# A change to a kernel

A Trainium2 kernel in raw Bass. Each change is traced through the code before it is run; then its result is given, and at the end why.

## The inputs

From the reference program:

~~~python
kernel_name = 'mk_adaln_d2_jaxref_r8_93f8ba'
~~~

The reference program's inputs, by name, type and shape:

~~~text
L0_attn_x: float32 [8, 512, 128]
L0_attn_Wq: float32 [128, 128]
L0_attn_bq: float32 [128]
L0_attn_Wk: float32 [128, 8]
L0_attn_bk: float32 [8]
L0_attn_Wv: float32 [128, 8]
L0_attn_bv: float32 [8]
L0_attn_Wo: float32 [128, 128]
L0_attn_bo: float32 [128]
L0_ffn_wg: float32 [128, 8]
L0_ffn_w1: float32 [8, 128, 512]
L0_ffn_b1: float32 [8, 512]
L0_ffn_w2: float32 [8, 512, 128]
L0_ffn_b2: float32 [8, 128]
L0_c: float32 [8, 128]
L0_wmod: float32 [128, 768]
L1_attn_qkv_w: float32 [384, 128]
L1_attn_temperature: float32 [16, 1, 1]
L1_attn_proj_w: float32 [128, 128]
L1_attn_proj_b: float32 [128]
L1_ffn_wqkv: float32 [2, 128, 1536]
L1_ffn_q_scale: float32 [2, 64]
L1_ffn_k_scale: float32 [2, 64]
L1_ffn_wo: float32 [2, 512, 128]
L1_ffn_ln_g: float32 [2, 128]
L1_ffn_ln_b: float32 [2, 128]
L1_ffn_w1: float32 [2, 128, 682]
L1_ffn_b1: float32 [2, 682]
L1_ffn_w2: float32 [2, 341, 128]
L1_ffn_b2: float32 [2, 128]
L1_c: float32 [8, 128]
L1_wmod: float32 [128, 768]
~~~

## The kernel

This version passes the check below. Parts that the changes do not touch are left out, as marked.

~~~python
import math
from contextlib import ExitStack, contextmanager
import numpy as np
import concourse.bass as bass
from concourse import mybir
F32 = mybir.dt.float32
BF16 = mybir.dt.bfloat16
I32 = mybir.dt.int32
ALU = mybir.AluOpType
ACT = mybir.ActivationFunctionType
AX = mybir.AxisListType
P = 128
B, N, C = 8, 512, 128
NT = B * N
H, D = 16, 8
# ... lines 16 to 24 left out
E, F = 8, 512
CAP = NT * 5 // 4 // E
PAIRS, HD = 4, 64
# ... lines 28 to 34 left out
class Program:
    def __init__(self, nc, ctx, ins):
        self.nc, self.ctx, self.ins, self.sems = nc, ctx, ins, {}
# ... lines 38 to 40 left out
    def sb(self, name, shape, dt=F32):
        self.count += 1
        return self.held[-1].enter_context(self.nc.sbuf_tensor(f"{name}_sb{self.count}", shape, dt))
# ... lines 44 to 49 left out
    def sem(self, name):
        if name not in self.sems:
            self.sems[name] = self.ctx.enter_context(self.nc.semaphore(name))
        return self.sems[name]
    def dram(self, name, shape, dt=F32):
        return self.nc.dram_tensor(name, shape, dt, kind="Internal").ap()
def setup(g):
    nc, ins = g.nc, g.ins
    g.pair = [g.ctx.enter_context(nc.psum_tensor(f"banks{i}", [P, 2, 512], F32)) for i in range(4)]
    g.bank = [g.pair[i // 2][:, i % 2, :] for i in range(8)]
    g.ident = g.sb("ident", [P, P])
# ... lines 61 to 69 left out
    ld, prod = g.sem("setup_loaded"), g.sem("mod_products")
    v, ex = g.sem("setup_vector"), g.sem("exp_of_c")
    with nc.Block() as block:
        @block.sync
        def _(sp):
            for dst, src in ((g.ident[:, :], ins["ident"]), (g.mean_w[:, :], ins["mean_w"]),
                             (g.maskf[:, :, :], ins["masks"]),
                             (cT[:, :, :], ins["cT"]), (wmod[:, :, :], ins["wmod"])):
                sp.dma_start(dst, src).then_inc(ld, 16)
        @block.scalar
        def _(act):
            act.wait_ge(ld, 80)
            act.activation(sil[:, :, :], cT[:, :, :], ACT.Exp, scale=-1.0).then_inc(ex, 1)
        @block.tensor
        def _(pe):
            pe.wait_ge(ld, 80)
            pe.wait_ge(v, 5)
            for layer in range(2):
                for j in range(6):
                    at = 16 * j + 8 * layer
                    mm = pe.matmul(g.bank[0][:, at:at + B], wmod[:, layer, j * C:(j + 1) * C],
                                   sil[:, layer, :], start=(layer + j == 0), stop=True, skip_group_check=True)
            mm.then_inc(prod, 1)
# ... lines 93 to 118 left out
def setup_projection(g):
# ... lines 120 to 147 left out
    g.ns = {n: g.sem("n_" + n) for n in (
        "x_loaded0", "x_loaded1", "mean", "xc", "sq", "var", "veps", "rstd", "spread", "rstd_psum", "xh", "h")}
    g.ps = {n: g.sem("p_" + n) for n in (
# ... lines 151 to 155 left out
        def _(sp):
            for dst, src in ((g.wq[:, :, :, :], g.ins["wqkv"]), (g.pcol[:, 0:5], g.ins["pcol"]),
                             (g.rope[:, :, :], g.ins["rope"]), (g.bv[:, :], g.ins["bv"])):
                sp.dma_start(dst, src).then_inc(s["setup"], 16)
        @block.gpsimd
        def _(pool):
            pool.memset(g.ones_w[:, :], 1.0)
            pool.memset(g.minus_half[:, :], -0.5).then_inc(s["part3"], 2)
            pool.memset(g.vpad[:, :, :, :], 0.0).then_inc(s["v_padded"], 1)
            pool.wait_ge(s["v_padded"], 1)
            pool.memset(g.vpad[:, :, :, D:2 * D], 1.0)
        @block.vector
        def _(dve):
            dve.wait_ge(s["setup"], 64)
            dve.reciprocal(g.pcol[:, 5:6], g.pcol[:, 4:5]).then_inc(s["setup_dve"], 1)
            dve.wait_ge(s["setup_dve"], 1)
            dve.tensor_scalar(g.pcol[:, 5:6], g.pcol[:, 5:6], 1.0 / D, None, ALU.mult)
# ... lines 173 to 201 left out
        mm = pe.matmul(g.bank[1][:, c:c + 1], g.sq[:, c * P:(c + 1) * P], g.mean_w[:, 0:1],
                       start=True, stop=True, skip_group_check=True)
    mm.then_inc(s["var"], 1)
def norm_epsilon(g, dve, m):
# ... lines 206 to 208 left out
    dve.tensor_scalar(g.nvar[:, :], g.bank[1][:, 0:CH], LN_EPS, None, ALU.add).then_inc(s["veps"], 1)
# ... lines 210 to 224 left out
        mm = pe.matmul(g.bank[1][:, c * P:(c + 1) * P], g.nspread[:, c, :], g.ident[:, :],
                       start=True, stop=True, skip_group_check=True)
    mm.then_inc(s["rstd_psum"], 1)
def norm_finish(g, dve, m, slot, scale, shift, col, readers):
# ... lines 229 to 233 left out
    for sem, value in readers:
        dve.wait_ge(sem, value)
# ... lines 236 to 238 left out
def project(g, layer, x):
# ... lines 240 to 244 left out
    with nc.Block() as block:
        @block.sync
        def _(sp):
            def batch(it, slot, last):
                if not isinstance(it, int):
                    sp.wait_ge(g.ns["xc"], it + (base + 1))
                    norm_load(g, sp, it + (base + 2), slot, x[it + (2 - lo)])
                sp.wait_ge(s["v_stored"], it * 17 + 1)
                sp.dma_start(g.v_dram[it].rearrange("c p m -> p c m"),
                             g.vpad[:, :, :, :].rearrange("p c h w -> p c (h w)")).then_inc(s["v_stored"], 16)
                for w in range(2):
                    sp.wait_ge(s["part3"], it * 2 + w + 3)
                    for part in range(PARTS):
                        sp.dma_start(g.qk_dram[it, w, :, part].rearrange("u d h n -> u (d h) n"),
                                     g.parts[:, w, part, :]).then_inc(s["parts_stored"], 16)
            for slot in range(2):
                norm_load(g, sp, lo + base + slot, slot, x[slot])
            paired(sp, lo, hi, batch)
            sp.wait_ge(s["parts_stored"], hi * 2 * PARTS * 16)
            sp.wait_ge(s["v_stored"], hi * 17)
# ... lines 265 to 380 left out
        def _(dve):
            def rotate(it, w, slot):
                dve.wait_ge(s["qk_psum"], it * 4 + 2 * w + 1)
                dve.wait_ge(s["rot"], it * 2)
                dve.scalar_tensor_tensor(out=g.ra[:, w, :], in0=g.bank[2 + 2 * w][:, :],
                                         scalar=g.pcol[:, 2 * w:2 * w + 1], in1=g.rope[:, 0, :],
                                         op0=ALU.add, op1=ALU.mult).then_inc(s["ra"], 1)
                dve.wait_ge(s["qk_psum"], it * 4 + 2 * w + 2)
                dve.scalar_tensor_tensor(out=g.rb[:, w, :], in0=g.bank[3 + 2 * w][:, :],
                                         scalar=g.pcol[:, 2 * w + 1:2 * w + 2], in1=g.rope[:, 1, :],
                                         op0=ALU.add, op1=ALU.mult).then_inc(s["rb"], 1)
# ... lines 392 to 394 left out
                dve.tensor_tensor(g.qk[:, 2 * slot + w, :], g.ra[:, w, :], g.rb[:, w, :], ALU.add).then_inc(s["rot"], 1)
# ... lines 396 to 461 left out
def setup_attention(g):
# ... lines 463 to 483 left out
    g.as_ = {n: g.sem("a_" + n) for n in (
# ... lines 485 to 487 left out
    g.loaded = [g.sem(f"a_loaded{i}") for i in range(UNITS)]
    g.attention_setups += 1
    n_setup = g.attention_setups
    with nc.Block() as block:
        @block.sync
        def _(sp):
            sp.dma_start(g.wo[:, :, :], g.ins["wo"]).then_inc(g.as_["setup"], 16)
            sp.dma_start(g.bo[:, :], g.ins["bo"]).then_inc(g.as_["setup"], 16)
            sp.wait_ge(g.as_["setup"], 32 * n_setup)
        @block.gpsimd
        def _(pool):
            pool.memset(g.K[64:RM, :, :, :], 1.0).then_inc(g.as_["ones_set"], 1)
            pool.wait_ge(g.as_["ones_set"], n_setup)
            pool.memset(g.zero[:, :], 0.0).then_inc(g.as_["zero_set"], 1)
            pool.wait_ge(g.as_["zero_set"], n_setup)
def attend(g, layer, x, x_out):
# ... lines 504 to 522 left out
    with nc.Block() as block:
        @block.sync
        def _(sp):
            def load(i, u, wait_pv=None):
# ... lines 527 to 560 left out
            def batch(i, first, last):
                for q in range(UNITS):
# ... lines 563 to 568 left out
                    if not (first and q == 0):
                        keep(i, q - 1)
                    u = m_unit(q, first, last)
                    if u is not None:
                        move_max(i, u)
                    if q == 0 and not first:
                        pack(i)
                    if q == 3:
                        if not first:
                            store(i)
                        sp.dma_start(g.xres[:, :], x[i - lo]).then_inc(s["x_loaded"], 16)
            for u in range(3):
                load(lo, u)
# ... lines 582 to 589 left out
        def _(pe):
# ... lines 591 to 616 left out
            def b_tile(i, q, k, h):
# ... lines 618 to 624 left out
                elif ring == 0 and (not isinstance(i, int) or i):
# ... lines 626 to 646 left out
            def batch(i, first, last):
                for q in range(UNITS):
                    u, m = a_unit(q, last), m_unit(q, first, last)
                    for k in range(CH):
                        for h in range(UH):
# ... lines 652 to 658 left out
                            elif h == 3 and not (first and q == 0):
                                pv(i, q - 1, CH - 1)
                            if (q, k, h) == (2, 0, 2) and not first:
# ... lines 662 to 671 left out
        def _(act):
            def exp(i, q, k, h):
# ... lines 674 to 676 left out
                if h == 0 and (q or not isinstance(i, int) or i):
# ... lines 678 to 689 left out
            def batch(i, first, last):
                for q in range(UNITS):
                    m = m_unit(q, first, last)
                    for k in range(CH):
                        for h in range(UH):
                            exp(i, q, k, h)
                            if (k, h) == (1, 1) and not (first and q == 0):
# ... lines 697 to 704 left out
        def _(pool):
            def split_max(i, u):
# ... lines 707 to 710 left out
                pool.tensor_tensor(g.mcols[:, :, 0, :], m, g.zero[:, 0:per].rearrange("p (k h) -> p k h", h=UH),
                                   ALU.add).then_inc(s["mpart1"], 1)
# ... lines 713 to 715 left out
                pool.tensor_tensor(g.mcols[:, :, 1, :], g.mres[:, :, :],
                                   g.zero[:, 0:per].rearrange("p (k h) -> p k h", h=UH), ALU.add).then_inc(s["mpart2"], 1)
# ... lines 718 to 720 left out
            def mask_future(i, q, k):
# ... lines 722 to 725 left out
                pool.tensor_tensor(g.seen[:, 0:1], g.zero[:, 0:1], g.zero[:, 0:1], ALU.add)
# ... lines 727 to 733 left out
            def residual(i):
# ... lines 735 to 737 left out
                pool.tensor_tensor(g.xnew[:, :], g.ytmp[:, :], g.xres[:, :], ALU.add).then_inc(s["xnew"], 1)
            def batch(i, first, last):
                for q in range(UNITS):
                    m = m_unit(q, first, last)
                    if m is not None:
                        split_max(i, m)
                    for k in range(CH):
                        if (q, k) == (1, 3) and not first:
# ... lines 746 to 748 left out
                        if (q, k) == (2, 2) and not first:
# ... lines 750 to 756 left out
        def _(dve):
# ... lines 758 to 771 left out
            def output(i):
                gate = g.mod[:, 2, bass.ds(i - 1, 1)] if not isinstance(i, int) else g.mod[:, 2, i - 1:i]
                dve.wait_ge(s["yacc"], i)
                dve.wait_ge(s["xnew"], i - 1)
                dve.tensor_scalar(g.ytmp[:, :], MB[:, :], g.bo[:, layer:layer + 1], gate, ALU.add, ALU.mult)\
                   .then_inc(s["ytmp"], 1)
            def batch(i, first, last):
                for q in range(UNITS):
                    u = a_unit(q, last)
                    for k in range(CH):
                        for h in range(UH):
                            if u is not None:
                                maxima(i, u, k, h)
                            if (q, k, h) == (2, 0, 3) and not first:
                                output(i)
                            if q == 1 and k < 2 and h % 2 == 1 and not first:
# ... lines 788 to 796 left out
def setup_experts(g):
    nc = g.nc
    g.wg = g.sb("wg", [P, E])
    g.route_c = g.sb("route_c", [P, P + 3 * E])
    g.htok = g.sb("htok", [P, NT // P, C])
    g.logits = g.sb("logits", [P, NT // P, E])
# ... lines 803 to 805 left out
    g.gs = {n: g.sem("g_" + n) for n in (
        "setup", "x_loaded", "sq", "turned", "htok", "lpsum", "logits",
        "vec", "counts", "zeros", "zeroed", "scattered", "picked", "pturned", "pscaled", "x2", "x2_stored")}
    s = g.gs
    with nc.Block() as block:
        @block.gpsimd
        def _(pool):
            pool.memset(g.htok[:, :, :], 0.0).then_inc(s["zeros"], 1)
        @block.sync
        def _(sp):
            sp.wait_ge(s["zeros"], 1)
            rows = g.slots.rearrange("(p r) c -> p r c", p=P)
            n = NT // P
            sp.dma_start(rows[:, 0:n, :], g.htok[:, :, :]).then_inc(s["zeroed"], 16)
            sp.dma_start(rows[:, n:, :], g.htok[:, 0:E * CAP // P - n, :]).then_inc(s["zeroed"], 16)
            sp.wait_ge(s["zeroed"], 32)
def gate(g, x):
    nc, s = g.nc, g.gs
    base = B
    with nc.Block() as block:
        @block.sync
        def _(sp):
            def batch(it, slot, last):
                if not isinstance(it, int):
                    sp.wait_ge(g.ns["xc"], it + (base + 1))
                    norm_load(g, sp, it + (base + 2), slot, x[it + 2])
            sp.dma_start(g.wg[:, :], g.ins["wg"]).then_inc(s["setup"], 16)
            sp.dma_start(g.route_c[:, :], g.ins["route_c"]).then_inc(s["setup"], 16)
            for slot in range(2):
                norm_load(g, sp, base + slot, slot, x[slot])
            paired(sp, 0, B, batch)
        @block.tensor
        def _(pe):
            def batch(it, slot, last):
# ... lines 840 to 846 left out
                for c in range(CH):
                    mm = pe.transpose(g.bank[2][:, c * P:(c + 1) * P], g.h[:, c * P:(c + 1) * P], g.ident[:, :])
                mm.then_inc(s["turned"], 1)
                pe.wait_ge(s["logits"], it)
                for c in range(CH):
                    mm = pe.matmul(g.bank[3][:, c * E:(c + 1) * E], g.h[:, c * P:(c + 1) * P], g.wg[:, :],
# ... lines 853 to 859 left out
        def _(act):
            def batch(it, slot, last):
                if not last:
                    norm_square(g, act, it + (base + 1), slot ^ 1)
            norm_square(g, act, base, 0)
            paired(act, 0, B, batch)
        @block.gpsimd
        def _(pool):
            def batch(it, slot, last):
                norm_power(g, pool, it + base)
            paired(pool, 0, B, batch)
        @block.vector
        def _(dve):
            def chunks(tile, it):
                return tile[:, it * CH:(it + 1) * CH, :] if isinstance(it, int) else tile[:, bass.ds(it * CH, CH), :]
            def batch(it, slot, last):
                norm_repeat(g, dve, it + base)
                if not last:
                    norm_center(g, dve, it + (base + 1), slot ^ 1)
                norm_finish(g, dve, it + base, slot, 4, 3, it, [(s["lpsum"], it)])
                if not last:
                    norm_epsilon(g, dve, it + (base + 1))
                dve.wait_ge(s["turned"], it + 1)
                dve.tensor_scalar(chunks(g.htok, it), g.bank[2][:, :].rearrange("p (c n) -> p c n", c=CH),
                                  1.0, None, ALU.mult).then_inc(s["htok"], 1)
                dve.wait_ge(s["lpsum"], it + 1)
                dve.tensor_scalar(chunks(g.logits, it), g.bank[3][:, 0:CH * E].rearrange("p (c n) -> p c n", c=CH),
                                  1.0, None, ALU.mult).then_inc(s["logits"], 1)
            norm_center(g, dve, base, 0)
            norm_epsilon(g, dve, base)
            paired(dve, 0, B, batch)
def route(g):
    nc, s = g.nc, g.gs
    T = NT // P
    big = g.xc[:, 0:T * E].rearrange("p (t e) -> p t e", e=E)
    ex = g.sq[:, 0:T * E].rearrange("p (t e) -> p t e", e=E)
    hot = g.std[:, 0:T * E].rearrange("p (t e) -> p t e", e=E)
    cum = g.xh[:, 0:T * E].rearrange("p (t e) -> p t e", e=E)
    r = g.rstd[:, 0:10 * T].rearrange("p (n t) -> p n t", n=10)
    top, den, pick, pos, keep, slot = (r[:, n, :] for n in range(6))
    tri, rev = g.route_c[:, 0:P], g.route_c[:, P:P + E]
    base, ones = g.route_c[:, P + E:P + 2 * E], g.ones_w[:, 0:T]
    def wide(col):
        return col.unsqueeze(2).broadcast_to([P, T, E])
    def rows(c):
        return c.unsqueeze(1).broadcast_to([P, T, E])
    with nc.Block() as block:
        @block.vector
        def _(dve):
# ... lines 909 to 926 left out
            step(dve.tensor_copy(big, g.bank[5][:, 0:T * E].rearrange("p (t e) -> p t e", e=E)))
            for e in range(E):
                scan = dve.tensor_tensor_scan(ex[:, :, e], ones, big[:, :, e], 0.0, ALU.mult, ALU.add)
                step(scan)
            step(dve.tensor_tensor(ex, ex, big, ALU.subtract))
            step(dve.tensor_tensor(cum, ex, g.bank[4][:, 0:T * E].rearrange("p (t e) -> p t e", e=E), ALU.add))
            step(dve.tensor_tensor(big, cum, hot, ALU.mult))
            step(dve.reduce_sum(pos, big, AX.X))
            step(dve.tensor_scalar(keep, pos, float(CAP), None, ALU.is_le))
# ... lines 936 to 938 left out
            step(dve.scalar_tensor_tensor(out=slot, in0=slot, scalar=-1.0, in1=pos, op0=ALU.add, op1=ALU.add))
            step(dve.tensor_tensor(slot, slot, keep, ALU.mult))
            step(dve.tensor_copy(g.slot_out[:, :], slot))
            step(dve.tensor_scalar(keep, keep, -float(E * CAP), float(E * CAP), ALU.mult, ALU.add))
            step(dve.tensor_tensor(slot, slot, keep, ALU.add))
            step(dve.tensor_copy(g.slot_in[:, :], slot))
            g.route_steps = n
        @block.scalar
        def _(act):
            act.wait_ge(s["vec"], 2)
            act.activation(ex, big, ACT.Exp).then_inc(s["sq"], 1)
        @block.tensor
        def _(pe):
            pe.wait_ge(s["vec"], 10)
            flat = g.std[:, 0:T * E]
            pe.matmul(g.bank[4][:, 0:T * E], tri, flat, start=True, stop=True)
            pe.matmul(g.bank[5][:, 0:T * E], g.ones_w[:, :], flat, start=True, stop=True).then_inc(s["counts"], 1)
    with nc.Block() as block:
        @block.gpsimd
        def _(pool):
            for t in range(T):
                pool.indirect_dma_start(g.slots, bass.IndirectOffsetOnAxis(ap=g.slot_in[:, t:t + 1], axis=0),
# ... lines 961 to 1058 stand in the diff
    with nc.Block() as block:
        @block.gpsimd
        def _(pool):
            for it in range(B):
                if it >= 2:
                    pool.wait_ge(s["picked"], it - 1)
                for t in range(it * CH, (it + 1) * CH):
                    pool.indirect_dma_start(g.htok[:, t, :], None, g.answers,
                                            bass.IndirectOffsetOnAxis(ap=g.slot_out[:, t:t + 1], axis=0))\
                        .then_inc(gathered[it % 2], 16)
        @block.sync
        def _(sp):
            def batch(it, slot, last):
                sp.wait_ge(s["x2"], it)
                sp.dma_start(g.x_in[:, :], x1[it]).then_inc(s["x_loaded"], 16)
                sp.wait_ge(s["x2"], it + 1)
                sp.dma_start(x2[it], g.xh[:, :]).then_inc(s["x2_stored"], 16)
            paired(sp, 0, B, batch)
            sp.wait_ge(s["x2_stored"], B * 16)
        @block.vector
        def _(dve):
            def batch(it, slot, last):
                at, col = slice(it * CH, (it + 1) * CH), slice(it, it + 1)
                if not isinstance(it, int):
                    at, col = bass.ds(it * CH, CH), bass.ds(it, 1)
                dve.wait_ge(gathered[slot], it * (8 * CH) + 8 * CH * (2 - slot))
                dve.wait_ge(s["pturned"], it)
                dve.tensor_tensor(g.xc[:, :].rearrange("p (c n) -> p c n", c=CH), g.htok[:, at, :],
                                  g.gate_w[:, at].unsqueeze(2).broadcast_to([P, CH, C]), ALU.mult)\
# ... lines 1088 to 1090 left out
                dve.tensor_scalar(g.sq[:, :], g.bank[2][:, :], g.mod[:, 5, col], None, ALU.mult)\
# ... lines 1092 to 1095 left out
                dve.tensor_tensor(g.xh[:, :], g.sq[:, :], g.x_in[:, :], ALU.add).then_inc(s["x2"], 1)
            paired(dve, 0, B, batch)
        @block.tensor
        def _(pe):
            with pe.Fori(0, B) as it:
                pe.wait_ge(s["picked"], it + 1)
                pe.wait_ge(s["pscaled"], it)
                for c in range(CH):
                    mm = pe.transpose(g.bank[2][:, c * P:(c + 1) * P], g.xc[:, c * P:(c + 1) * P], g.ident[:, :])
                mm.then_inc(s["pturned"], 1)
def setup_local(g):
    nc = g.nc
    g.lw = g.sb("lw", [P, 2, 3 * INNER])
    g.lwo = g.sb("lwo", [P, 2, PAIRS, C])
    g.lw1 = g.sb("lw1", [P, 2, 2 * HID])
    g.lw2 = g.sb("lw2", [P, 2, HC, C])
# ... lines 1112 to 1114 left out
    g.turn = g.sb("l_turn", [P, 2, 2, 2, CH, HD])
# ... lines 1116 to 1118 left out
    g.xs = g.sb("l_xs", [P, N])
# ... lines 1120 to 1155 left out
    g.ls = {n: g.sem("l_" + n) for n in (
        "setup", "xr_loaded", "xf_loaded", "proj", "sq", "ss", "clip", "inv", "t1", "t2", "tsum", "kn",
        "qk_turned", "qk", "v_psum", "v", "scores", "max", "nbias", "exp", "rsum", "pnorm",
        "turned", "pt", "pv", "o", "wo", "x1", "s2", "mean", "xc", "sq2", "var", "veps", "rstd", "spread", "rstd_psum",
        "xh", "h", "gate_psum", "gate", "gelu", "value_psum", "hidden", "y2", "x2", "final", "stored")}
    g.v_shifted = [g.sem(f"l_v_shifted{c}") for c in range(CH)]
    g.xs_loaded = [g.sem(f"l_xs_loaded{c}") for c in range(CH)]
    s = g.ls
    with nc.Block() as block:
        @block.sync
        def _(sp):
            for dst, src in ((g.lw[:, :, :], g.ins["lw"]), (g.lwo[:, :, :, :], g.ins["lwo"]),
                             (g.lw1[:, :, :], g.ins["lw1"]), (g.lw2[:, :, :, :], g.ins["lw2"]),
                             (g.lcol[:, :, :], g.ins["lcol"]), (g.xpos[:, :, :, :], g.ins["xpos"]),
                             (g.lqk[:, :, :, :], g.ins["lqk"]), (g.bandf[:, :, :], g.ins["band"])):
                sp.dma_start(dst, src).then_inc(s["setup"], 16)
            sp.wait_ge(s["setup"], 8 * 16)
        @block.vector
        def _(dve):
            dve.memset(g.minus_half[:, :, :], -0.5)
            dve.memset(g.graw[:, :, :], 0.0)
            dve.wait_ge(s["setup"], 8 * 16)
            dve.tensor_copy(g.band[:, :, :, :], g.bandf[:, :, :].unsqueeze(2).broadcast_to([P, 2, PAIRS, P]))
            for layer in range(2):
                for w in range(2):
                    dve.tensor_tensor(
                        g.turn[:, layer, w, :, :, :], g.xpos[:, 2 * w:2 * w + 2, :, :],
                        g.lqk[:, layer, 2 * w:2 * w + 2, :].unsqueeze(2).broadcast_to([P, 2, CH, HD]), ALU.mult)
        @block.gpsimd
        def _(pool):
            pool.memset(g.kr[:, :, 0:W], 0.0)
            pool.memset(g.vs[:, 0, :], 0.0)
            pool.memset(g.xs[:, :], 0.0)
            pool.memset(g.s2[:, :], 0.0)
def local_input(g, x, h_out):
    nc, stored = g.nc, g.sem("h_stored")
    base = 3 * B
    with nc.Block() as block:
        @block.sync
        def _(sp):
            def batch(it, slot, last):
                if not isinstance(it, int):
                    sp.wait_ge(g.ns["xc"], it + (base + 1))
                    norm_load(g, sp, it + (base + 2), slot, x[it + 2])
                sp.wait_ge(g.ns["h"], it + (base + 1))
                sp.dma_start(h_out[it], g.h[:, :]).then_inc(stored, 16)
            for slot in range(2):
                norm_load(g, sp, base + slot, slot, x[slot])
            paired(sp, 0, B, batch)
            sp.wait_ge(stored, B * 16)
        @block.tensor
        def _(pe):
            def batch(it, slot, last):
                if not last:
                    norm_mean(g, pe, it + (base + 1), slot ^ 1)
                norm_spread(g, pe, it + base)
                if not last:
                    norm_variance(g, pe, it + (base + 1))
            norm_mean(g, pe, base, 0)
            norm_variance(g, pe, base)
            paired(pe, 0, B, batch)
        @block.scalar
        def _(act):
            def batch(it, slot, last):
                if not last:
                    norm_square(g, act, it + (base + 1), slot ^ 1)
            norm_square(g, act, base, 0)
            paired(act, 0, B, batch)
        @block.gpsimd
        def _(pool):
            def batch(it, slot, last):
                norm_power(g, pool, it + base)
            paired(pool, 0, B, batch)
        @block.vector
        def _(dve):
            def batch(it, slot, last):
                norm_repeat(g, dve, it + base)
                if not last:
                    norm_center(g, dve, it + (base + 1), slot ^ 1)
                norm_finish(g, dve, it + base, slot, 4, 3, it + B, [(stored, it * 16)])
                if not last:
                    norm_epsilon(g, dve, it + (base + 1))
            norm_center(g, dve, base, 0)
            norm_epsilon(g, dve, base)
            paired(dve, 0, B, batch)
def local_layers(g, x_in, x_mid, x_out, x3):
# ... lines 1242 to 1245 left out
    col = lambda layer, n: g.lcol[:, layer, n:n + 1]
    def after(it, per, n):
        return it * per + n if not isinstance(it, int) else max(it * per + n, 0)
    def passes(engine, batch, drain):
        batch(0, 0, 0, 0, 0, False)
        batch(1, 0, 0, 0, 1, False)
        with engine.Fori(2, B - 1) as it:
# ... lines 1253 to 1256 left out
        with engine.Fori(B + 2, 2 * B - 1) as it:
# ... lines 1258 to 1260 left out
    def layer_of(it, new):
        return (0 if it < B else 1) if isinstance(it, int) else new
    def layer_at(it, a, new):
        return layer_of(it, new) if a < CH else new
    with nc.Block() as block:
        @block.sync
        def _(sp):
            def source(b, layer):
                return x_in[b] if layer == 0 else x_mid[b - B]
            def load_xs(b, c, layer):
                if layer == 1:
                    sp.wait_ge(s["stored"], (b - (B - 1)) * 16)
                x, at = source(b, layer), c * P
                lower = 1 if c == 0 else at
                sp.dma_start(g.xs[0:C // 2, at:at + P], x[0:C // 2, at:at + P]).then_inc(g.xs_loaded[c], 16)
                sp.dma_start(g.xs[C // 2:C, lower:at + P], x[C // 2:C, lower - 1:at + P - 1])\
# ... lines 1277 to 1281 left out
            def store(it, layer):
                if layer == 1:
                    sp.wait_ge(s["final"], it - B)
                    sp.dma_start(x_out[it - (1 + B)], g.xo[:, :]).then_inc(s["stored"], 16)
                else:
                    sp.wait_ge(s["x2"], it)
                    sp.dma_start(x_mid[it - 1], g.xo[:, :]).then_inc(s["stored"], 16)
# ... lines 1289 to 1314 left out
            sp.wait_ge(s["stored"], hi * 16)
        @block.tensor
        def _(pe):
            def project(it, a, layer):
# ... lines 1319 to 1322 left out
                if a > 2 or not isinstance(it, int) or it:
                    pe.wait_ge(s["v"], it * CH + a - 2)
                for w in range(2):
                    mm = pe.matmul(QK[:, w, :], g.xs[:, c * P:(c + 1) * P], g.lw[:, layer, w * INNER:(w + 1) * INNER],
                                   start=True, stop=True)
                mm.then_inc(s["proj"], 1)
            def values(it, a, layer, projected):
# ... lines 1330 to 1332 left out
                pe.matmul(VB[:, :], g.xs[:, c * P:(c + 1) * P], g.lw[:, layer, 2 * INNER:3 * INNER],
                          start=True, stop=True).then_inc(s["v_psum"], 1)
            def turn_item(it, a, w):
# ... lines 1336 to 1342 left out
                for p in range(PAIRS):
                    mm = pe.transpose(XB[:, p * P:(p + 1) * P],
                                      src[:, 2 * p:2 * p + 2, :].rearrange("p h d -> p (h d)"), g.ident[:, :])
# ... lines 1346 to 1361 left out
            def turn(it, t, e):
                pe.wait_ge(s["pnorm"], it * 2 * CH + 2 * t + e + 1)
                pe.wait_ge(s["pt"], it * 2 * CH + 2 * t + e)
                for p in range(PAIRS):
                    mm = pe.transpose(TB[:, p * P:(p + 1) * P], g.pn[:, t % 2, e, p, :], g.ident[:, :])
                mm.then_inc(s["turned"], 1)
# ... lines 1368 to 1398 left out
            def spread(it):
                pe.wait_ge(s["spread"], it)
                for c in range(CH):
                    mm = pe.transpose(YB[:, c * P:(c + 1) * P], g.cspread[:, c, :], g.ident[:, :])
# ... lines 1403 to 1409 left out
            def value(it, j, layer):
                w, at = min(P, HID - j * P), j * P
                pe.wait_ge(s["gate"], it * HC)
                pe.wait_ge(s["hidden"], (it - 1) * HC + j)
                pe.matmul(YB[0:w, :], g.lw1[:, layer, at:at + w], g.lh[:, :], start=True, stop=True)\
                  .then_inc(s["value_psum"], 1)
            def narrow(it, layer):
                pe.wait_ge(s["hidden"], it * HC)
                for j in range(HC):
                    w = min(P, HID - j * P)
                    mm = pe.matmul(YB[:, :], g.lw2[0:w, layer, j, :], g.hm[0:w, j, :], start=(j == 0),
                                   stop=(j == HC - 1), skip_group_check=True)
                mm.then_inc(s["y2"], 1)
            def batch(it, new, old, older, age, last):
                for t in range(CH):
                    earlier = age or t
                    ahead = not last or t < 2
                    if earlier:
                        turn(it, t - 1, 0)
# ... lines 1429 to 1439 left out
                    if earlier:
                        turn(it, t - 1, 1)
                    if not last or t < 3:
                        turn_item(it, t + 1, 0)
                    if t == 0 and age > 1:
                        narrow(it - 1, older)
# ... lines 1446 to 1462 left out
            def drain(it, old):
                turn(it, -1, 0)
                turn(it, -1, 1)
                narrow(it - 1, old)
# ... lines 1467 to 1475 left out
                narrow(it, old)
# ... lines 1477 to 1482 left out
        def _(act):
# ... lines 1484 to 1494 left out
            def exps(it, t, e):
                act.wait_ge(s["nbias"], it * CH + t + 1)
                act.wait_ge(s["pnorm"], after(it, 2 * CH, 2 * t + e - 3))
                for p in range(PAIRS):
                    head = 2 * p + e
                    last = act.activation(g.pe_[:, t % 2, e, p, :], SB[:, e, p * P:(p + 1) * P], ACT.Exp,
                                          bias=g.lnb[:, t % 2, e, p:p + 1], scale=g.linv[:, t, 0, head:head + 1],
                                          accum_out=g.lsm[:, t % 2, e, p:p + 1])
                last.then_inc(s["exp"], 1)
            def copy_pt(it, t, e):
                act.wait_ge(s["turned"], it * 2 * CH + 2 * t + e + 1)
# ... lines 1506 to 1518 left out
            def gelu(it):
                act.wait_ge(s["gate"], it * HC)
                act.wait_ge(s["hidden"], (it - 1) * HC)
# ... lines 1522 to 1555 left out
        def _(pool):
            def add_turned(it, a):
# ... lines 1558 to 1562 left out
                pool.tensor_tensor(g.lts[:, :, :, :], g.lt1[:, :, :, :], g.lt2[:, :, :, :], ALU.add)\
# ... lines 1564 to 1570 left out
            def normalise(it, t, e):
# ... lines 1572 to 1574 left out
                pool.wait_ge(s["turned"], after(it, 2 * CH, m - 3))
# ... lines 1576 to 1600 left out
        def _(dve):
            def table(a, layer, k, d, n):
                return g.turn[:, layer, :, k, a % CH, d].unsqueeze(2).broadcast_to([P, 2, NH, n])
# ... lines 1604 to 1652 left out
            def residual(it):
# ... lines 1654 to 1657 left out
                dve.tensor_tensor(g.s2[0:C // 2, :], g.xr[0:C // 2, :], YB[0:C // 2, :], ALU.add)\
                   .then_inc(s["s2"], 1)
                dve.tensor_tensor(g.s2[C // 2:C, 1:N], g.xr[C // 2:C, 0:N - 1], YB[C // 2:C, 0:N - 1], ALU.add)\
                   .then_inc(s["s2"], 1)
                dve.tensor_tensor(g.x1l[:, :], g.xr[:, :], YB[:, :], ALU.add).then_inc(s["x1"], 1)
# ... lines 1663 to 1666 left out
            def epsilon(it):
                dve.wait_ge(s["var"], it)
                dve.wait_ge(s["rstd"], it - 1)
                dve.tensor_scalar(g.cvar[:, :], YB[:, 0:CH], LN_EPS, None, ALU.add).then_inc(s["veps"], 1)
# ... lines 1671 to 1675 left out
            def finish_norm(it, layer):
# ... lines 1677 to 1681 left out
                dve.tensor_scalar(g.lh[:, :], g.cxh[:, :], col(layer, 0), col(layer, 1), ALU.mult, ALU.add)\
                   .then_inc(s["h"], 1)
            def gate(it, j, layer):
# ... lines 1685 to 1687 left out
                dve.tensor_scalar(g.graw[0:w, j, :], YB[0:w, :], g.lcol[0:w, layer, at:at + 1], None, ALU.add)\
                   .then_inc(s["gate"], 1)
            def hidden(it, j, layer):
# ... lines 1691 to 1694 left out
                dve.scalar_tensor_tensor(out=g.hm[0:w, j, :], in0=YB[0:w, :],
                                         scalar=g.lcol[0:w, layer, 3 + j:4 + j], in1=g.gl[0:w, j, :],
                                         op0=ALU.add, op1=ALU.mult).then_inc(s["hidden"], 1)
            def output(it, layer):
                x2 = g.xo if layer == 0 else g.x2l
                dve.wait_ge(s["y2"], it)
                dve.wait_ge(s["stored"], (it - 1) * 16)
                dve.scalar_tensor_tensor(out=x2[:, :], in0=YB[:, :], scalar=col(layer, 2), in1=g.x1l[:, :],
                                         op0=ALU.add, op1=ALU.add).then_inc(s["x2"], 1)
                if layer == 1:
                    at = it - 1
                    scale = g.mod[:, 5, bass.ds(at, 1)] if not isinstance(at, int) else g.mod[:, 5, at:at + 1]
                    dve.wait_ge(s["x2"], it)
                    dve.wait_ge(s["xf_loaded"], (it - B) * 16)
                    dve.scalar_tensor_tensor(out=g.xo[:, :], in0=x2[:, :], scalar=scale, in1=g.xf[:, :],
                                             op0=ALU.mult, op1=ALU.add).then_inc(s["final"], 1)
            def batch(it, new, old, older, age, last):
                for t in range(CH):
# ... lines 1713 to 1715 left out
                    if t == 0 and age > 1:
                        hidden(it - 1, 2, older)
# ... lines 1718 to 1722 left out
                    if t == 3 and age:
                        hidden(it, 0, old)
# ... lines 1725 to 1730 left out
                    if t == 3 and age:
                        hidden(it, 1, old)
# ... lines 1733 to 1749 left out
            def drain(it, old):
                hidden(it - 1, 2, old)
# ... lines 1752 to 1759 left out
                for j in range(HC):
                    hidden(it, j, old)
# ... lines 1762 to 1766 left out
            rotate(0, 1, 0)
            over_norm(0, 0)
            passes(dve, batch, drain)
def build(nc, ins, out):
    with ExitStack() as ctx:
        g = Program(nc, ctx, ins)
        g.qk_dram = g.dram("qk_dram", [2 * B, 2, UNITS, PARTS, D, UH, N], BF16)
        g.v_dram = g.dram("v_dram", [2 * B, CH, P, H * VW])
        g.o_dram = g.dram("o_dram", [2 * B * UNITS, P, N])
        x1, x2, x3, hx, hy = (g.dram(n, [B, P, N]) for n in ("x1", "x2", "x3", "hx", "hy"))
        g.slots = g.dram("slots", [E * CAP, C])
        g.answers = g.dram("answers", [E * CAP, C])
        g.slots_by_expert = g.slots.rearrange("(e s p) c -> e p s c", e=E, p=P)
        g.answers_by_expert = g.answers.rearrange("(e s p) c -> e p s c", e=E, p=P)
        setup(g)
        with g.memory():
            setup_projection(g)
            with g.memory():
                setup_attention(g)
                project(g, 0, ins["xT"])
                attend(g, 0, ins["xT"], x1)
# ... lines 1788 to 1795 stand in the diff
                setup_attention(g)
                project(g, 1, x2)
                attend(g, 1, x2, x3)
            local_input(g, x3, hx)
        with g.memory():
            setup_local(g)
            local_layers(g, hx, hy, out, x3)
def heads_to_partitions(w):
    lead = w.shape[:-1]
    return np.ascontiguousarray(
        np.moveaxis(w.reshape(*lead, UNITS, UH, D), -1, -2).reshape(*lead, C))
def constants():
    i = np.arange(P)
    later = (i[None, :] > i[:, None])
    masks = np.stack([np.where(later, NEG, 0.0), np.where(later.T, NEG, 0.0)], 1).astype(np.float32)
    pos = np.arange(N, dtype=np.float32)
    freqs = (1.0 / np.float32(10000.0) ** (np.arange(0, D, 2, dtype=np.float32) / np.float32(D))).astype(np.float32)
    ang = (pos[:, None] * freqs[None, :]).astype(np.float32)
    cos, sin = np.cos(ang).T, np.sin(ang).T
    c8, s8 = np.concatenate([cos, -cos]), np.concatenate([sin, sin])
    rope = np.stack([heads_to_partitions(np.tile(t, (H, 1)).T).T for t in (c8, s8)], 1).astype(np.float32)
    tri = (i[:, None] <= i[None, :]).astype(np.float32)
    e = np.arange(E, dtype=np.float32)
    route_c = np.concatenate([tri, np.tile(np.concatenate([E - e, e * CAP, np.ones(E)]), (P, 1))], 1)
    half = np.arange(0, HD, 2, dtype=np.float32)
    f = 1.0 / np.float32(10000.0) ** (half / np.float32(HD))
# ... lines 1822 to 1824 left out
    xs = ((half + np.float32(0.4 * HD)) / np.float32(1.4 * HD))[None, :] ** power[:, None]
    xs = np.concatenate([xs, xs], -1)
    sign = np.concatenate([-np.ones(HD // 2), np.ones(HD // 2)])
    xs_q = xs * QK_SCALE
    tables = [np.cos(ang) * xs_q, np.sin(ang) * sign * xs_q, np.cos(ang) / xs, np.sin(ang) * sign / xs]
# ... lines 1830 to 1834 left out
    return {"route_c": route_c.astype(np.float32), "xpos": np.ascontiguousarray(xpos),
            "band": band.astype(np.float32),
            "ident": np.eye(P, dtype=np.float32), "mean_w": np.full((P, P), 1.0 / C, np.float32),
            "masks": masks, "rope": np.ascontiguousarray(rope)}
def layouts(a):
    h2p = heads_to_partitions
    turn = np.r_[D // 2:D, 0:D // 2]
    def turned(w):
        return w.reshape(*w.shape[:-1], H, D)[..., turn].reshape(w.shape)
# ... lines 1844 to 1847 left out
    zero = np.zeros((C, C), np.float32)
    w1 = a["L1_attn_qkv_w"].T
    wqkv = np.stack([
        np.stack([h2p(wq), h2p(turned(wq)), h2p(wk), h2p(turned(wk)), wv, zero], 1),
        np.stack([h2p(w1[:, 0:C]), h2p(w1[:, C:2 * C]), w1[:, 2 * C:3 * C], zero, zero, zero], 1)], 1)
    temp = np.repeat(a["L1_attn_temperature"].reshape(H), D)
    pcol = np.stack([h2p(bq), h2p(turned(bq)), h2p(bk), h2p(turned(bk)), h2p(temp)], 1)
# ... lines 1855 to 1866 left out
    lw2 = np.zeros((P, 2, HC, C), np.float32)
# ... lines 1868 to 1870 left out
    return {
        "wg": a["L0_ffn_wg"], "ew1": a["L0_ffn_w1"],
        "ew2": a["L0_ffn_w2"].reshape(E, F // P, P, C).transpose(0, 2, 1, 3),
        "eb1": a["L0_ffn_b1"].reshape(E, F // P, P).transpose(0, 2, 1),
        "eb2": np.repeat(a["L0_ffn_b2"][:, None, :], P, 1),
        "lw": a["L1_ffn_wqkv"].transpose(1, 0, 2),
        "lqk": np.tile(np.stack([qs, qs[:, turn_l], ks, ks[:, turn_l]], 1), (P, 1, 1, 1)),
        "lwo": a["L1_ffn_wo"].reshape(2, PAIRS, P, C).transpose(2, 0, 1, 3),
        "lw1": a["L1_ffn_w1"].transpose(1, 0, 2), "lw2": lw2, "lcol": lcol,
        "xT": a["L0_attn_x"].transpose(0, 2, 1),
# ... lines 1881 to 1886 left out
def kernel(**inputs):
# ... lines 1888 to 1892 left out
    ins = {k[3:]: nc.dram_tensor(k, v.shape, mybir.dt.from_np(v.dtype), kind="ExternalInput").ap()
           for k, v in arrays.items()}
    out = nc.dram_tensor("out_0", (B, C, N), F32, kind="ExternalOutput").ap()
    build(nc, ins, out)
    r = run_bass_kernel_spmd(nc, [arrays], core_ids=[0])
    return np.ascontiguousarray(r.results[0]["out_0"].transpose(0, 2, 1))
~~~

## The check

Each version is built for the chip and then run in the instruction-level simulator with its race detector on. The run must end, and the outputs must be finite and agree with the reference within bounds. A version can fail by a data race, a semaphore race, a deadlock, NaN or inf, wrong values, a read of memory that it has not written, or a refusal by the build. The simulator fills memory that was never written with NaN and refuses most reads of bytes that still belong to an earlier tile. The race detector takes semaphore waits and drains, with what follows from them, as order. Queue order serves between TensorE's matmuls and transposes, except in the row-tile case below; on another engine it does not order a compute instruction's write after an earlier compute instruction's read, whatever the distance. It also counts as data races, when nothing orders them, two engines on one PSUM bank and 32-partition quadrant, reads included; two matmuls from different row tiles of one tiling mode into one bank and quadrant; and two Pool instructions in which different Q7 cores both read or both write the same 16 partitions, the cores being counted from each operand's start partition. A wait on an engine's compute instruction covers its earlier compute instructions. Most reads of SBUF or PSUM bytes last written under another tensor's name are refused, padding included.

## Change 1, to the kernel above

~~~diff
--- before.py
+++ after.py
@@ -961,98 +961,135 @@
                                         g.htok[:, t, :], None, bounds_check=E * CAP - 1, oob_is_err=False)\
                     .then_inc(s["scattered"], 16)
             pool.wait_ge(s["scattered"], 16 * T)
+        @block.sync
+        def _(sp):
+            for e in range(2):
+                load_weights(g, sp, e, e)
 def setup_expert_loop(g):
     g.ew1 = g.sb("ew1", [P, 2, F])
     g.ew2 = g.sb("ew2", [P, 2, F])
     g.eb1 = g.sb("eb1", [P, 2, F // P])
     g.eb2 = g.sb("eb2", [P, 2, C])
-    g.eh = g.sb("eh", [P, F // P, CAP])
-    g.exT = g.sb("exT", [P, CAP])
+    g.eh = g.sb("eh", [P, 2, F // P, CAP])
+    g.exT = g.sb("exT", [P, 2, CAP])
     g.es = {n: g.sem("e_" + n) for n in ("turned", "xT", "hidden", "relu", "answer", "biased", "stored")}
     g.eload = [g.sem(f"e_loaded{i}") for i in range(2)]
+    g.ewload = [g.sem(f"e_weights{i}") for i in range(2)]
+def load_weights(g, sp, e, par):
+    sp.dma_start(g.ew1[:, par, :], g.ins["ew1"][e]).then_inc(g.ewload[par], 16)
+    sp.dma_start(g.ew2[:, par, :].rearrange("p (f c) -> p f c", c=C), g.ins["ew2"][e]).then_inc(g.ewload[par], 16)
+    sp.dma_start(g.eb1[:, par, :], g.ins["eb1"][e]).then_inc(g.ewload[par], 16)
+    sp.dma_start(g.eb2[:, par, :], g.ins["eb2"][e]).then_inc(g.ewload[par], 16)
 def experts(g):
     nc, s = g.nc, g.es
-    ST = CAP // P
+    ST, FT = CAP // P, F // P
     HALF = CAP // 2
     xs = [g.qk[:, :, :], g.ra[:, :, :]]
     ys = [g.rb[:, :, :], g.res[:, :, :]]
     def tile(t):
         return t.rearrange("p a n -> p (a n)")[:, 0:CAP].rearrange("p (s c) -> p s c", c=C)
+    def pairs(engine, two):
+        two(0, True, False)
+        with engine.Fori(1, E // 2 - 1) as i:
+            two(i, False, False)
+        two(E // 2 - 1, False, True)
     with nc.Block() as block:
         @block.sync
         def _(sp):
-            def load(e, par):
-                sp.dma_start(g.ew1[:, par, :], g.ins["ew1"][e]).then_inc(g.eload[par], 16)
-                sp.dma_start(g.ew2[:, par, :].rearrange("p (f c) -> p f c", c=C), g.ins["ew2"][e])\
-                  .then_inc(g.eload[par], 16)
-                sp.dma_start(g.eb1[:, par, :], g.ins["eb1"][e]).then_inc(g.eload[par], 16)
-                sp.dma_start(g.eb2[:, par, :], g.ins["eb2"][e]).then_inc(g.eload[par], 16)
+            def load_slots(e, par):
                 sp.dma_start(tile(xs[par]), g.slots_by_expert[e]).then_inc(g.eload[par], 16)
-            def two(i, last):
+            def two(i, first, last):
                 for par in range(2):
-                    if par == 0:
-                        sp.wait_ge(s["answer"], i * 2 * ST)
-                        load(i * 2 + 1, 1)
-                    sp.wait_ge(s["biased"], (i * 2 + par + 1) * ST)
-                    sp.dma_start(g.answers_by_expert[i * 2 + par], tile(ys[par])).then_inc(s["stored"], 16)
-                    if par == 0 and not last:
-                        load(i * 2 + 2, 0)
-            load(0, 0)
-            with sp.Fori(0, E // 2 - 1) as i:
-                two(i, False)
-            two(E // 2 - 1, True)
+                    e = i * 2 + par
+                    if not (last and par):
+                        if not (first and par == 0):
+                            sp.wait_ge(s["turned"], e)
+                            sp.wait_ge(s["answer"], e * ST)
+                            load_weights(g, sp, e + 1, par ^ 1)
+                            load_slots(e + 1, par ^ 1)
+                    sp.wait_ge(s["biased"], (e + 1) * ST)
+                    sp.dma_start(g.answers_by_expert[e], tile(ys[par])).then_inc(s["stored"], 16)
+            for e in range(2):
+                load_slots(e, e)
+            pairs(sp, two)
             sp.wait_ge(s["stored"], 16 * E)
         @block.tensor
         def _(pe):
-            with pe.Fori(0, E // 2) as i:
+            def turn(e, par, nth):
+                pe.wait_ge(g.eload[par], nth * 16 + 16)
+                pe.wait_ge(s["xT"], e * 2)
+                for t in range(ST):
+                    bank, col = (g.bank[0], t * P) if t < 4 else (g.bank[1], 0)
+                    mm = pe.transpose(bank[:, col:col + P], tile(xs[par])[:, t, :], g.ident[:, :])
+                mm.then_inc(s["turned"], 1)
+            def widen(e, par, nth):
+                pe.wait_ge(g.ewload[par], nth * 64 + 64)
+                pe.wait_ge(s["xT"], e * 2 + 2)
+                for f in range(FT):
+                    for half in range(2):
+                        n = f * 2 + half
+                        if not (isinstance(e, int) and e * 8 + n < 4):
+                            pe.wait_ge(s["relu"], e * 8 + n - 3)
+                        pe.matmul(g.bank[2 + n % 4][:, 0:HALF], g.ew1[:, par, f * P:(f + 1) * P],
+                                  g.exT[:, par, half * HALF:(half + 1) * HALF], start=True, stop=True)\
+                          .then_inc(s["hidden"], 1)
+            def narrow(e, par):
+                pe.wait_ge(s["relu"], e * 8 + 8)
+                for t in range(ST):
+                    if not (isinstance(e, int) and e * ST + t < 2):
+                        pe.wait_ge(s["biased"], e * ST + t - 1)
+                    bank = g.bank[6 + t % 2]
+                    for f in range(FT):
+                        mm = pe.matmul(bank[:, 0:C], g.eh[:, par, f, t * P:(t + 1) * P],
+                                       g.ew2[:, par, f * C:(f + 1) * C], start=(f == 0), stop=(f == FT - 1))
+                    mm.then_inc(s["answer"], 1)
+            def two(i, first, last):
                 for par in range(2):
-                    pe.wait_ge(g.eload[par], i * 80 + 80)
-                    pe.wait_ge(s["xT"], (i * 2 + par) * 2)
-                    for t in range(ST):
-                        bank, col = (g.bank[0], t * P) if t < 4 else (g.bank[1], 0)
-                        mm = pe.transpose(bank[:, col:col + P], tile(xs[par])[:, t, :], g.ident[:, :])
-                    mm.then_inc(s["turned"], 1)
-                    pe.wait_ge(s["xT"], (i * 2 + par) * 2 + 2)
-                    for f in range(F // P):
+                    e = i * 2 + par
+                    widen(e, par, i)
+                    if not (last and par):
+                        turn(e + 1, par ^ 1, i + par)
+                    narrow(e, par)
+            turn(0, 0, 0)
+            pairs(pe, two)
+        @block.scalar
+        def _(act):
+            def two(i, first, last):
+                for par in range(2):
+                    e = i * 2 + par
+                    if not first:
+                        act.wait_ge(s["answer"], (e - 1) * ST)
+                    for f in range(FT):
                         for half in range(2):
                             n = f * 2 + half
-                            pe.wait_ge(s["relu"], (i * 2 + par) * 8 + n - 3) if n >= 4 else None
-                            pe.matmul(g.bank[2 + n % 4][:, 0:HALF], g.ew1[:, par, f * P:(f + 1) * P],
-                                      g.exT[:, half * HALF:(half + 1) * HALF], start=True, stop=True)\
-                              .then_inc(s["hidden"], 1)
-                    pe.wait_ge(s["relu"], (i * 2 + par) * 8 + 8)
-                    for t in range(ST):
-                        if t >= 2:
-                            pe.wait_ge(s["biased"], (i * 2 + par) * ST + t - 1)
-                        for f in range(F // P):
-                            mm = pe.matmul(g.bank[6 + t % 2][:, 0:C], g.eh[:, f, t * P:(t + 1) * P],
-                                           g.ew2[:, par, f * C:(f + 1) * C], start=(f == 0), stop=(f == F // P - 1))
-                        mm.then_inc(s["answer"], 1)
-                    pe.wait_ge(s["biased"], (i * 2 + par + 1) * ST)
-        @block.scalar
-        def _(act):
-            with act.Fori(0, E // 2) as i:
-                for par in range(2):
-                    act.wait_ge(s["answer"], (i * 2 + par) * ST)
-                    for f in range(F // P):
-                        for half in range(2):
-                            n = f * 2 + half
-                            act.wait_ge(s["hidden"], (i * 2 + par) * 8 + n + 1)
-                            act.activation(g.eh[:, f, half * HALF:(half + 1) * HALF], g.bank[2 + n % 4][:, 0:HALF],
-                                           ACT.Relu, bias=g.eb1[:, par, f:f + 1]).then_inc(s["relu"], 1)
+                            act.wait_ge(s["hidden"], e * 8 + n + 1)
+                            act.activation(g.eh[:, par, f, half * HALF:(half + 1) * HALF],
+                                           g.bank[2 + n % 4][:, 0:HALF], ACT.Relu, bias=g.eb1[:, par, f:f + 1])\
+                               .then_inc(s["relu"], 1)
+            pairs(act, two)
         @block.vector
         def _(dve):
-            with dve.Fori(0, E // 2) as i:
+            def copy_turned(e, par):
+                dve.wait_ge(s["turned"], e + 1)
+                if not (isinstance(e, int) and e < 2):
+                    dve.wait_ge(s["hidden"], (e - 1) * 8)
+                dve.tensor_copy(g.exT[:, par, 0:512], g.bank[0][:, :]).then_inc(s["xT"], 1)
+                dve.tensor_copy(g.exT[:, par, 512:CAP], g.bank[1][:, 0:CAP - 512]).then_inc(s["xT"], 1)
+            def bias(e, par, t):
+                if t == 0 and not (isinstance(e, int) and e < 2):
+                    dve.wait_ge(s["stored"], (e - 1) * 16)
+                dve.wait_ge(s["answer"], e * ST + t + 1)
+                dve.tensor_tensor(tile(ys[par])[:, t, :], g.bank[6 + t % 2][:, 0:C], g.eb2[:, par, :],
+                                  ALU.add).then_inc(s["biased"], 1)
+            def two(i, first, last):
                 for par in range(2):
-                    dve.wait_ge(s["turned"], i * 2 + par + 1)
-                    dve.wait_ge(s["hidden"], (i * 2 + par) * 8)
-                    dve.tensor_copy(g.exT[:, 0:512], g.bank[0][:, :]).then_inc(s["xT"], 1)
-                    dve.tensor_copy(g.exT[:, 512:CAP], g.bank[1][:, 0:CAP - 512]).then_inc(s["xT"], 1)
-                    dve.wait_ge(s["stored"], (i * 2 + par) * 16)
+                    e = i * 2 + par
+                    if not (last and par):
+                        copy_turned(e + 1, par ^ 1)
                     for t in range(ST):
-                        dve.wait_ge(s["answer"], (i * 2 + par) * ST + t + 1)
-                        dve.tensor_tensor(tile(ys[par])[:, t, :], g.bank[6 + t % 2][:, 0:C], g.eb2[:, par, :],
-                                          ALU.add).then_inc(s["biased"], 1)
+                        bias(e, par, t)
+            copy_turned(0, 0)
+            pairs(dve, two)
 def combine(g, x1, x2):
     nc, s = g.nc, g.gs
     gathered = [g.sem(f"g_gathered{i}") for i in range(2)]
@@ -1788,8 +1825,8 @@
             with g.memory():
                 setup_experts(g)
                 gate(g, x1)
+                setup_expert_loop(g)
                 route(g)
-                setup_expert_loop(g)
                 experts(g)
                 combine(g, x1, x2)
             with g.memory():
~~~

### Trace

1. Diff, in order.
- `route`, second block: sync now runs `load_weights(g, sp, e, e)` for experts 0 and 1.
- `setup_expert_loop`: `eh` and `exT` gain a parity dimension; new semaphores `ewload[0..1]`.
- `load_weights`: four DMAs into `ew1`, `ew2`, `eb1`, `eb2`, each adding 16 to `ewload[par]`.
- `experts`: `pairs` peels trips 0 and 3 around `Fori(1, 3)`.
- Sync: slots (`eload`, 16 each), weights (`ewload`, 64), stores (`stored`, 16).
- PE: `turn` on banks 0 and 1, `widen` on 2 to 5, `narrow` on 6 and 7. The closing wait on `biased` is gone.
- ACT: `eh[:, par]`, waits on `answer` and `hidden`.
- DVE: `copy_turned` into `exT[:, par]`, `bias` into `ys[par]`, with the `stored` wait relaxed.
- `build`: `setup_expert_loop` precedes `route`.

2. Constants: CAP = 640, ST = 5, FT = 4, HALF = 320, E = 8. Growth is 4·640·4 = 10240 bytes for `eh` and 2560 for `exT`, 12800 per partition. The projection allocations are left out, so no total can be formed. Operand slices stay 2-D: `g.eh[:, par, f, t * P:(t + 1) * P]` is 128 by 128, and both `exT` halves are 320 columns within one bank's 512.

3. Early weights. Are the tensors present before the DMA? `setup_expert_loop(g)` now runs before `route(g)`, so yes. The printed part of `route` uses `xc`, `sq`, `std`, `xh`, `rstd`, `htok`, none of them a weight tile. The DMAs may outlive the block, but `pe.wait_ge(g.ewload[par], nth * 64 + 64)` with nth = 0 needs all four. ACT reads `eb1` after `hidden`, DVE reads `eb2` after `answer`; both follow that PE wait.

4. Weight reuse. At sync e = 1: `turned >= 1`, `answer >= 5`, then expert 2 goes to parity 0. Expert 0's matmuls and ReLUs are done by answer 5. DVE's last read of `eb2[0]` is covered by sync's earlier `biased >= 5`. At e = 4: `answer >= 20`, `biased >= 20` passed, expert 5 replaces 3. At e = 6: 30 and 30, expert 7 replaces 5. Closed. Counts: `widen` for expert 5 waits on `ewload[1] >= 192`, its third load. `turn(5, 1, 2)` waits on `eload[1] >= 48`; `turn(2, 0, 1)` waits on `eload[0] >= 32`. Each is the full issued total, because the next load of that parity comes after `turned` or `answer`.

5. Banks 0 and 1. `turn(e)` waits on `xT >= 2e`, which covers both copies of expert e−1. `widen(e)` waits on `xT >= 2e+2`. `copy_turned(e)` overwrites `exT[par]` after `hidden >= 8(e-1)`, which means the matmuls of e−2 are complete. Closed for e = 2 (8) and e = 7 (48).

6. Banks 2 to 5 and `eh`. Matmul number 8e+n waits on `relu >= 8e+n-3`, the reader of number 8e+n−4 in that bank. At e = 0, n = 4 the value is 1. ACT writes `eh[par]` for e ≥ 2 after `answer >= 5(e-1)`, so `narrow(e-2)` is finished. The first pair uses each half once. Closed.

7. Does it deadlock? PE `turn(e+1)` needs slots e+1. Sync issues those after `answer >= 5e` and `biased >= 5e`. PE has then run `narrow(e-1)`. DVE has `copy_turned(e)`, whose `turned >= e+1` was met before `narrow(e-1)`, and then `bias(e-1)`. For e = 1: slots 2 need 5 and 5; DVE got past `copy_turned(1)` because slots 1 were loaded at the start. No cycle. At the last trip no turn or load for expert 8 is issued.

8. Stores. Sync per expert: `sp.wait_ge(s["biased"], (e + 1) * ST)`, then a DMA with `.then_inc(s["stored"], 16)`. Sync waits on `stored` only at the end, for 128. DVE waits, at t = 0 and e ≥ 2, by `dve.wait_ge(s["stored"], (e - 1) * 16)`. Experts 0 and 1 make no `stored` wait. By hand:
- `biased` = 5: sync issues store 0 from `ys[0]`.
- DVE runs `bias(1, ...)` into `ys[1]`; `biased` reaches 10.
- Sync, having issued the loads for expert 2, issues store 1 from `ys[1]`, on the same semaphore.
- DVE reaches `bias(2, 0, 0)` and waits on `stored >= 16`.

Is store 0 known complete before store 1 is issued? Sync's waits in between are `turned >= 1`, `answer >= 5`, `biased >= 10`; none is on `stored`. The loads between them use other semaphores. So 32 increments are issued against a wait for 16. The Trainium skill's DMA page states that completion is not FIFO per issuing engine, and that with two DMAs in flight on one semaphore a wait can be filled by the later DMA's engines before the earlier one has landed. Unless another chain orders store 0 first, the wait for 16 can thus be met by store 1's increments while store 0 still reads `ys[0]`. The removed code waited on `stored >= 16e` at expert e, the whole issued total, and had no such mixture.

9. Could another chain order store 0 before `bias(2, 0)`? DVE's `copy_turned(2)` waits on `turned >= 3`, behind `eload[0] >= 32`, the slots load for expert 2. That load is issued after store 0 but is a separate DMA. The chain closes only if that load's completion shows store 0's too, which is left open here. The pattern repeats in the loop: at e = 4 the wait is 48 with stores 2 and 3 both issued.

10. Banks 6 and 7. ST is odd, so `(e-1, t=4)` and `(e, t=0)` both use bank 6. `narrow(e)` at t = 0 waits on `biased >= 5e-1`, which leaves out tile index 5e−1, exactly that `(e-1, 4)`. Does something else cover it? For e = 1..6, `turn(e+1)` precedes `narrow(e)` on PE and waits on slots e+1, which sync issued after `biased >= 5e`. Covered. For e = 7 no such turn runs. `narrow(7)` waits on `biased >= 34` and `relu >= 64`. `widen(7)`'s weights were issued after `biased >= 30`, and `xT >= 16` precedes `bias(6)` in DVE order. Nothing orders DVE's read in `bias(6, 4)`, the 35th increment, before PE's write of bank 6. This is a second fault, a data race near the end.

11. Weighing. The bank 6 pair lacks order in the code, and the wait on `stored` likely does. The wait on `stored` is met at expert 2, the first `Fori` trip; the bank 6 conflict comes only at expert 7. Without that order `ys[0]` is also open to an overwrite during its store, so a data race report is the nearest alternative, but the wait on `stored` comes before that write. Space is not decidable from the printed lines. The forecast is a semaphore race at `dve.wait_ge(s["stored"], (e - 1) * 16)`.

Verdict before the run: it fails with a semaphore race (chance of passing: 4 in 100).

### Result

The version failed with a data race.

~~~text
PsumBankConflict: PSUM bank conflict (core 0): PE WRITE(banks3) and the earlier DVE READ(banks3) both use PSUM bank 6, partitions 0-31, and nothing orders them: the earlier instruction is DVE instruction #830 and engine PE is only synchronized with DVE instructions through #829.
Prior Instruction I-5875 : DVE TensorTensor wait:S[e_answer]>=35 out=[dt.float32@rb_sb30_set+512:[[1024, 128], [1, 128]]] in=[dt.float32@banks3_set:[[1024, 128], [1, 128]], dt.float32@eb2_sb68_set:[[256, 128], [1, 128]]] op=AluOpType.add  update:S[e_biased]++1
Current Instruction I-5571 :  PE Matmult wait:S[e_biased]>=34 out=[dt.float32@banks3_set:[[1024, 128], [1, 128]]] in=[dt.float32@ew2_sb66_set+512:[[1024, 128], [1, 128]], dt.float32@eh_sb69_set+2560:[[5120, 128], [1, 128]]] start_tensor_calc=True stop_tensor_calc=False tile_size=(128, 128) tile_position=(0, 0) 
~~~

## Trying a fix

Step 10 found it: PE's `biased >= 34` is `narrow(7)` at t = 0, while DVE #830, the 35th increment, still reads bank 6. That wait must reach 35. To rule out step 8's suspected mixed `stored` wait as well, sync must finish each store before issuing the next.

~~~diff
--- before.py
+++ after.py
@@ -1009,4 +1009,5 @@
                             load_slots(e + 1, par ^ 1)
                     sp.wait_ge(s["biased"], (e + 1) * ST)
+                    sp.wait_ge(s["stored"], e * 16)
                     sp.dma_start(g.answers_by_expert[e], tile(ys[par])).then_inc(s["stored"], 16)
             for e in range(2):
@@ -1038,5 +1039,5 @@
                 for t in range(ST):
                     if not (isinstance(e, int) and e * ST + t < 2):
-                        pe.wait_ge(s["biased"], e * ST + t - 1)
+                        pe.wait_ge(s["biased"], e * ST + max(t - 1, 0))
                     bank = g.bank[6 + t % 2]
                     for f in range(FT):
~~~

At t = 0 PE now waits for 5e, the last bank 6 reader; t = 1 already waits for 5e, and later tiles keep their counts. Store e follows all 16e earlier increments, so DVE's wait for 16(e-1) counts finished stores only. `bias(e-1)` and the stores need nothing from `narrow(e)`, so no cycle arises, and no memory is added. The remaining risk is a fault in `combine` or later, which the run has not yet reached. Chance of passing: 88 in 100.

The patched version passed the check.

The run confirms that the wait for 35 removes the reported conflict; nothing was run on a chip. The patch cures it by added order: PE waits for the last `bias` tile of the expert before, and sync lets only one store be outstanding. The sentence that the stores need nothing from `narrow(e)` is too wide: store e needs it, through `bias(e)`. No cycle arises, because the changed wait of `narrow(e)` at t = 0 is only for `bias(e-1)`, which needs stores up to e−3 alone. Two uses of "must" are too strong: alternating banks over all tiles, or one `stored` semaphore per parity, would also do. The `stored` hunk was not tested alone.

## Why change 1 failed

The check text counts two engines on one PSUM bank and quadrant as a data race, reads included, unless waits order them. Before the change, PE's `pe.wait_ge(s["biased"], (i * 2 + par + 1) * ST)` closed each expert. On a chip overlapping accesses raise `PSUM_COLLISION` and give wrong data, by the Trainium skill's PSUM page, though `widen(7)` in between makes overlap unlikely.

The trace in hindsight. Step 10 found the exact fault. Step 11 went wrong by ranking `dve.wait_ge(s["stored"], (e - 1) * 16)` first because expert 2 comes earlier. The run reported the conflict at expert 7 and nothing at that wait; why is not shown.

The concern in steps 8 and 9 does not hold in this kernel. Store 1's increments are not ordered after DVE's wait, but they are ordered after store 0's, since `biased >= 10` follows `copy_turned(2)` and so the slots load for expert 2, issued after store 0. The patched version adds `sp.wait_ge(s["stored"], e * 16)`, so its pass does not tell whether the check would have refused the old order. Step 9 names only `copy_turned(2)`; `copy_turned(3)` also precedes `bias(2, 0)`, behind slots issued after store 1. By the Trainium skill's DMA page each engine's increment lands after that engine's earlier writes, and store and load, with 128 partitions each, use the same 16 engines; so the load's completion shows that the store's writes and increments have landed, and no mixed count remains. It shows something about reads too: within one ring a later packet's write comes after an earlier packet's read, so in each ring that both DMAs use, store 0 has read its part of `ys[0]` when the load completes. Nothing is ordered across engines. Steps 8 and 11 leave this out when they say that `ys[0]` can still be read or is open to an overwrite.

Before the run, step 10 was the better ground: the check text itself names two engines on one PSUM bank and quadrant as a data race, and no printed wait orders that pair.

To carry over. When a per-expert closing wait is removed and bank choice restarts with an odd tile count, compare the last tile's increment with the next expert's first wait, above all in the peeled last trip where a prefetch that supplied the order is absent.
